# Rescheduling the pipelined attention, routing and weight-staging steps across Activation, Vector, Pool and Tensor queues

A Trainium2 kernel in raw Bass, reviewed for correctness before it was run.

## The reference

~~~python
import numpy as np
import jax
import jax.numpy as jnp
def _softmax(x, axis=-1):
    return jax.nn.softmax(x, axis=axis)
def _gelu(x):
    return jax.nn.gelu(x, approximate=True)
def _silu(x):
    return jax.nn.silu(x)
def _sigmoid(x):
    return jax.nn.sigmoid(x)
def _layernorm(x, axis=-1, eps=1e-05):
    m = jnp.mean(x, axis=axis, keepdims=True)
    v = jnp.var(x, axis=axis, keepdims=True)
    return (x - m) / jnp.sqrt(v + eps)
def _scatter_add(tgt, idx, src, axis=0):
    return tgt.at[idx].add(src)
def _segment_sum(src, seg, n):
    return jax.ops.segment_sum(src, seg, n)
kernel_name = 'mk_seq_preln_d1_jaxref_r8_e18716'
def setup_inputs(seed: int=0):
    np.random.seed(seed)
    _w = jnp.asarray
    def _L0_attn_setup():
        import jax, jax.numpy as jnp
        import numpy as np
        B, N, E = (4, 512, 256)
        H_DIM = 256
        HEADS = 16
        DH = H_DIM // HEADS
        LN_EPS = 1e-05
        def _heads(t):
            b, n, _ = t.shape
            return t.reshape(b, n, HEADS, DH).transpose(0, 2, 1, 3)
        def _layernorm(x, g, b):
            mu = jnp.mean(x, axis=-1, keepdims=True)
            var = jnp.mean(jnp.square(x - mu), axis=-1, keepdims=True)
            return (x - mu) * jax.lax.rsqrt(var + LN_EPS) * g + b
        key = jax.random.key(seed)
        ks = jax.random.split(key, 10)
        s = 1.0 / np.sqrt(E)
        so = 1.0 / np.sqrt(H_DIM)
        return {'x': jax.random.normal(ks[0], (B, N, E), jnp.float32), 'Wqk': jax.random.normal(ks[1], (E, H_DIM), jnp.float32) * s, 'bqk': jnp.zeros((H_DIM,), jnp.float32), 'Wv': jax.random.normal(ks[2], (E, H_DIM), jnp.float32) * s, 'bv': jnp.zeros((H_DIM,), jnp.float32), 'Wu': jax.random.normal(ks[3], (E, H_DIM), jnp.float32) * s, 'bu': jnp.zeros((H_DIM,), jnp.float32), 'Wo': jax.random.normal(ks[4], (H_DIM, E), jnp.float32) * so, 'bo': jnp.zeros((E,), jnp.float32), 'ln_g': jnp.ones((H_DIM,), jnp.float32), 'ln_b': jnp.zeros((H_DIM,), jnp.float32)}
    _L0_attn_in = _L0_attn_setup()
    def _L0_ffn_setup():
        import jax, jax.numpy as jnp
        import numpy as np
        NUM_EXPERTS = 8
        TOP_K = 2
        EMB = 256
        MLP = 512
        B, S = (4, 128)
        key = jax.random.key(seed)
        ks = jax.random.split(key, 5)
        scale_x = 1.0
        return {'x': jax.random.normal(ks[0], (B, S, EMB), dtype=jnp.float32), 'gate_kernel': jax.random.normal(ks[1], (EMB, NUM_EXPERTS), dtype=jnp.float32) / np.sqrt(EMB), 'w0_kernel': jax.random.normal(ks[2], (NUM_EXPERTS, EMB, MLP), dtype=jnp.float32) / np.sqrt(EMB), 'w1_kernel': jax.random.normal(ks[3], (NUM_EXPERTS, EMB, MLP), dtype=jnp.float32) / np.sqrt(EMB), 'wo_kernel': jax.random.normal(ks[4], (NUM_EXPERTS, MLP, EMB), dtype=jnp.float32) / np.sqrt(MLP)}
    _L0_ffn_in = _L0_ffn_setup()
    _d = {'L0_attn_x': _L0_attn_in['x'], 'L0_attn_Wqk': _L0_attn_in['Wqk'], 'L0_attn_bqk': _L0_attn_in['bqk'], 'L0_attn_Wv': _L0_attn_in['Wv'], 'L0_attn_bv': _L0_attn_in['bv'], 'L0_attn_Wu': _L0_attn_in['Wu'], 'L0_attn_bu': _L0_attn_in['bu'], 'L0_attn_Wo': _L0_attn_in['Wo'], 'L0_attn_bo': _L0_attn_in['bo'], 'L0_attn_ln_g': _L0_attn_in['ln_g'], 'L0_attn_ln_b': _L0_attn_in['ln_b'], 'L0_ffn_gate_kernel': _L0_ffn_in['gate_kernel'], 'L0_ffn_w0_kernel': _L0_ffn_in['w0_kernel'], 'L0_ffn_w1_kernel': _L0_ffn_in['w1_kernel'], 'L0_ffn_wo_kernel': _L0_ffn_in['wo_kernel']}
    _x0 = _d['L0_attn_x']
    _d['L0_attn_x'] = jax.random.normal(jax.random.fold_in(jax.random.key(seed), 1), (4, 512, 256), dtype=_x0.dtype)
    del _x0
    return _d
def reference(L0_attn_x, L0_attn_Wqk, L0_attn_bqk, L0_attn_Wv, L0_attn_bv, L0_attn_Wu, L0_attn_bu, L0_attn_Wo, L0_attn_bo, L0_attn_ln_g, L0_attn_ln_b, L0_ffn_gate_kernel, L0_ffn_w0_kernel, L0_ffn_w1_kernel, L0_ffn_wo_kernel):
    def _L0_attn_ref(x, Wqk, bqk, Wv, bv, Wu, bu, Wo, bo, ln_g, ln_b):
        import jax, jax.numpy as jnp
        import numpy as np
        B, N, E = (4, 512, 256)
        H_DIM = 256
        HEADS = 16
        DH = H_DIM // HEADS
        LN_EPS = 1e-05
        def _heads(t):
            b, n, _ = t.shape
            return t.reshape(b, n, HEADS, DH).transpose(0, 2, 1, 3)
        def _layernorm(x, g, b):
            mu = jnp.mean(x, axis=-1, keepdims=True)
            var = jnp.mean(jnp.square(x - mu), axis=-1, keepdims=True)
            return (x - mu) * jax.lax.rsqrt(var + LN_EPS) * g + b
        q = x @ Wqk + bqk
        k = x @ Wqk + bqk
        v = jax.nn.silu(x @ Wv + bv)
        u = jax.nn.silu(x @ Wu + bu)
        q = jax.nn.elu(_heads(q))
        kh = jax.nn.elu(_heads(k))
        vh = _heads(v)
        kv = jnp.einsum('bhnd,bhne->bhde', kh, vh)
        out = jnp.einsum('bhnd,bhde->bhne', q, kv)
        out = out.transpose(0, 2, 1, 3).reshape(x.shape[0], x.shape[1], H_DIM)
        out = _layernorm(out, ln_g, ln_b)
        out = u * out
        return out @ Wo + bo
    def _L0_ffn_ref(x, gate_kernel, w0_kernel, w1_kernel, wo_kernel):
        import jax, jax.numpy as jnp
        import numpy as np
        NUM_EXPERTS = 8
        TOP_K = 2
        EMB = 256
        MLP = 512
        B, S = (4, 128)
        gate_logits = jnp.einsum('bsd,de->bse', x, gate_kernel)
        top_k_weights, top_k_indices = jax.lax.top_k(gate_logits, TOP_K)
        top_k_weights = jax.nn.softmax(top_k_weights.astype(jnp.float32), axis=-1).astype(x.dtype)
        one_hot = jax.nn.one_hot(top_k_indices, NUM_EXPERTS, dtype=x.dtype)
        combine = jnp.einsum('bsk,bske->bse', top_k_weights, one_hot)
        h0 = jnp.einsum('bsd,edm->bsem', x, w0_kernel)
        h1 = jnp.einsum('bsd,edm->bsem', x, w1_kernel)
        inter = jax.nn.silu(h0) * h1
        out = jnp.einsum('bse,bsem,emd->bsd', combine, inter, wo_kernel)
        return out
    x = L0_attn_x
    x = x + _L0_attn_ref(_layernorm(x, axis=-1), L0_attn_Wqk, L0_attn_bqk, L0_attn_Wv, L0_attn_bv, L0_attn_Wu, L0_attn_bu, L0_attn_Wo, L0_attn_bo, L0_attn_ln_g, L0_attn_ln_b)
    x = x + _L0_ffn_ref(_layernorm(x, axis=-1), L0_ffn_gate_kernel, L0_ffn_w0_kernel, L0_ffn_w1_kernel, L0_ffn_wo_kernel)
    return x
_drawn_inputs = setup_inputs
def setup_inputs(seed=0):
    import zlib
    import numpy as np
    out = dict(_drawn_inputs(seed))
    spreads = {'L0_attn_bqk': (0.0, 0.1),
     'L0_attn_bv': (0.0, 0.1),
     'L0_attn_bu': (0.0, 0.1),
     'L0_attn_bo': (0.0, 0.1),
     'L0_attn_ln_g': (1.0, 0.2),
     'L0_attn_ln_b': (0.0, 0.1)}
    factors = {}
    for name, (base, spread) in spreads.items():
        noise = np.random.default_rng([zlib.crc32(name.encode()), seed]).standard_normal(out[name].shape)
        drawn = base * np.exp(spread * noise) if base else spread * noise
        out[name] = jnp.asarray(drawn.astype(out[name].dtype))
    for name, factor in factors.items():
        out[name] = (out[name] * factor).astype(out[name].dtype)
    return out
~~~

## The kernel before

This version passed the check below.

Parts that the change does not touch are left out, as marked.

~~~python
import concourse.bass as bass
from concourse import mybir
from contextlib import ExitStack
def linear_attention_then_top2_moe(nc, x, Wqk, bqk, Wv, bv, Wu, bu, Wo, bo, ln_g, ln_b, gate, w0, w1, wo, out):
    f32, f16, bf16, i32 = mybir.dt.float32, mybir.dt.float16, mybir.dt.bfloat16, mybir.dt.int32
    ALU, ACT, AX = mybir.AluOpType, mybir.ActivationFunctionType, mybir.AxisListType
    P = 128
    T, E = x.shape
    EXPERTS, _, MLP = w0.shape
    TILES = T // P
    PER = 4
    GROUPS = TILES // PER
    DH = 16
    KT = E // P
    MT = MLP // P
    EPS = 1e-5
    TOP = 2
    REGION = T + P
    SPARE = EXPERTS * REGION
    BLOCKS = (TOP * T + EXPERTS * (P - 1)) // P
    XW, WW, IW = 256.0, 256.0, 64.0
    HI, LO, COMB, TOK, ROW = 0, E // 2, E, E + EXPERTS, E + 16
    CH = 1024
    NCH = 3
    EW = NCH * CH
    sent = nc.dram_tensor("sent", (SPARE + P, ROW), f32).ap()
    ctx = ExitStack()
    with ctx:
        def sb(name, shape, dt):
            return ctx.enter_context(nc.sbuf_tensor(name, shape, dt))
        def pb(name, shape, dt):
            return ctx.enter_context(nc.psum_tensor(name, shape, dt))
        def sem(name):
            return ctx.enter_context(nc.semaphore(name))
# ... lines 35 to 55 left out
        BC = 4 * E // P
# ... lines 57 to 76 left out
        QR = 8
# ... lines 78 to 84 left out
        on = sb("on", [P, 2, E], f32)
        onT = sb("onT", [P, KT * P], f32)
        yT = sb("yT", [P, 2, KT * P], f32)
        x2 = sb("x2", [P, PER, E], f32)
# ... lines 89 to 93 left out
        zT = sb("zT", [P, KT * P], f32)
        rows = sb("rows", [P, QR, ROW], f32)
        lg = sb("lg", [P, PER, EXPERTS], f32)
        lg2 = sb("lg2", [P, PER, EXPERTS], f32)
        same = sb("same", [P, PER, EXPERTS], f32)
        first = sb("first", [P, PER, EXPERTS], f32)
        oh0 = sb("oh0", [P, PER, EXPERTS], f32)
        oh1 = sb("oh1", [P, PER, EXPERTS], f32)
# ... lines 102 to 108 left out
        k0 = sb("k0", [P, PER], f32)
        dm = sb("dm", [P, PER], f32)
        ex = sb("ex", [P, PER], f32)
        p0 = sb("p0", [P, PER], f32)
        p1 = sb("p1", [P, PER], f32)
        place = sb("place", [P, PER, EXPERTS], f32)
        slots = sb("slots", [P, TOP, PER], f32)
        slots_i = sb("slots_i", [P, 3, TOP, PER], i32)
        count = sb("count", [P, EXPERTS], f32)
        nblk = sb("nblk", [P, EXPERTS], f32)
# ... lines 119 to 124 left out
        def cut(words):
            at[0] += words
            return room[:, at[0] - words:at[0]]
        SL = 4
        blk = [cut(ROW) for _ in range(SL)]
# ... lines 130 to 147 left out
        pQT = pXT
        pO = [bank[5][:, 0:E]] * (TILES - PER) + [bank[n][:, 0:E] for n in range(PER)]
        pYT = bank[5][:, E:2 * E]
        pW = bank[6][:, 0:E]
        pZT = bank[7][:, 0:E]
# ... lines 153 to 169 left out
        s_gb = sem("s_gb")
        s_gbh = sem("s_gbh")
        s_stage = [sem(f"s_stage{n}") for n in range(NCH)]
        s_whi = sem("s_whi")
# ... lines 174 to 198 left out
        s_rs2 = sem("s_rs2")
        s_nm2 = sem("s_nm2")
        s_on = sem("s_on")
        s_onT = sem("s_onT")
        s_y = sem("s_y")
        s_YT = sem("s_YT")
        s_W = sem("s_W")
        s_x2 = sem("s_x2")
# ... lines 207 to 219 left out
        s_meta = sem("s_meta")
        s_dm = sem("s_dm")
        s_ex = sem("s_ex")
        s_chosen = sem("s_chosen")
        s_sofar = sem("s_sofar")
        s_place = sem("s_place")
        s_R = sem("s_R")
        s_slots = sem("s_slots")
        s_sent = [sem(f"s_sent{n}") for n in range(QR)]
        s_store = [sem(f"s_store{n}") for n in range(PER)]
        s_spare = sem("s_spare")
# ... lines 231 to 248 left out
        block = ctx.enter_context(nc.Block())
        CONST_STEPS = 19
        def weights_of(part, e, c0_, n):
            return part[:, bass.ds(e, 1), c0_:c0_ + n].rearrange("p a n -> p (a n)")
        def chunk_source(e, c):
            return (w0, w1, wo)[c][e, :, :].rearrange("(k p) n -> p k n", p=P)
        def chunk_view(c):
            w = MLP if c < 2 else E
            return stage[:, c, :].rearrange("p (k n) -> p k n", n=w)
        GROUP = [(0, 4), (4, 4), (8, 4), (12, 2), (14, 2)]
        FIRST_STEP, STEPS = -1, TILES + 13
        NCHUNK = NCH * EXPERTS
        def live(i):
            return 0 <= i < TILES
        def chunks_of(i):
            early, late = [2] * 5 + [1] * 9, NCHUNK - 19
            if i < len(early) - 1:
                return range(sum(early[:i + 1]), sum(early[:i + 2]))
            k = i - TILES - 2
            return [NCHUNK - late + k] if 0 <= k < late else []
        def stats_of(i):
            j = i - 5
            return [j] if 0 <= j < TILES - PER else list(range(j, TILES)) if j == TILES - PER else []
        def routed(i, lag):
            for n, (t0, nt) in enumerate(GROUP):
                if t0 + nt - 1 == i - lag:
                    return n
            return None
        def group_of(tile):
            return max(n for n, (t0, _) in enumerate(GROUP) if t0 <= tile)
        @block.sync
        def _(sp):
            def load_x(g):
                sp.dma_start(xall[:, PER * g:PER * g + PER, :],
                             x[P * PER * g:P * PER * (g + 1), :].rearrange("(t p) e -> p t e", p=P)).then_inc(s_xin[g], 16)
# ... lines 284 to 293 left out
            for i in range(FIRST_STEP, STEPS):
                for n in chunks_of(i):
                    if n + NCH < NCHUNK:
                        sp.wait_ge(s_wlo, n + 1)
                        sp.dma_start(chunk_view(n % NCH), chunk_source((n + NCH) // NCH, n % NCH))\
                          .then_inc(s_stage[n % NCH], 16)
                if i == 2:
                    sp.wait_ge(s_const, CONST_STEPS)
                    sp.dma_start(sent[SPARE:SPARE + P, :], padrows[:, :]).then_inc(s_spare, 16)
                    sp.dma_start(out[T:T + P, :], padrows[:, 0:E]).then_inc(s_spare, 16)
                if live(i - 8):
# ... lines 305 to 307 left out
            for e in range(EXPERTS // 2, EXPERTS):
                off = sp.value_load(padoff_i[0:1, e:e + 1], min_val=0, max_val=SPARE - P)
                sp.dma_start(sent[bass.ds(off, P), :], padrows[:, :]).then_inc(s_padS, 16)
            sp.wait_ge(s_table, 1)
            sp.wait_ge(s_padS, 16 * (EXPERTS // 2))
            sp.wait_ge(s_padA, 16 * (EXPERTS // 2))
            sp.wait_ge(s_spare, 32)
            for n in range(QR):
                sp.wait_ge(s_sent[n], 16 * TOP * TILES // QR)
            def load(j, slot):
                off = sp.value_load(boff_i[0:1, bass.ds(j, 1)], min_val=0, max_val=SPARE)
                sp.dma_start(blk[slot], sent[bass.ds(off, P), :]).then_inc(s_blk[slot], 16)
            for j in range(SL):
                load(j, j)
# ... lines 322 to 330 left out
        def _(pool):
# ... lines 332 to 361 left out
            g.iota(region0[:], [[0, PER], [REGION, EXPERTS]], base=0, channel_multiplier=0,
                   allow_small_or_imprecise_dtypes=True).then_inc(s_const, 1)
            g.iota(thresholds[:], [[0, EXPERTS], [P, TILES]], base=0, channel_multiplier=0,
                   allow_small_or_imprecise_dtypes=True).then_inc(s_const, 1)
            g.iota(blockno[:], [[1, BLOCKS], [0, EXPERTS]], base=0, channel_multiplier=0,
                   allow_small_or_imprecise_dtypes=True).then_inc(s_const, 1)
            g.iota(block128[:], [[P, BLOCKS]], base=0, channel_multiplier=0,
                   allow_small_or_imprecise_dtypes=True).then_inc(s_const, 1)
            g.iota(tokno[:], [[P, TILES]], base=0, channel_multiplier=1).then_inc(s_const, 1)
            g.memset(padrows[:], 0.0).then_inc(s_const, 1)
            pool.wait_ge(s_const, 17)
            g.iota(padrows[:, TOK:TOK + 1].bitcast(i32), [[0, 1]], base=T, channel_multiplier=1).then_inc(s_const, 1)
            g.memset(rows[:, :, TOK + 1:ROW], 0.0).then_inc(s_const, 1)
            def send(i, c):
                for n, (t0, nt) in enumerate(GROUP):
                    k = i - (t0 + nt + 11)
                    if 0 <= k < nt:
                        pool.wait_ge(s_slots, n + 1)
                        g.indirect_dma_start(sent, bass.IndirectOffsetOnAxis(slots_i[:, n % 3, c, k:k + 1], 0),
                                             rows[:, (t0 + k) % QR, :], None).then_inc(s_sent[(t0 + k) % QR], 16)
            for i in range(0, STEPS):
                if 0 <= i < GROUPS - 1:
                    ln1_scale(i + 1)
                if live(i - 8):
                    n = (i - 8) % 2
                    pool.wait_ge(s_mv3, i - 7)
                    g.tensor_scalar(ve3[:, n:n + 1], mv3[:, n, 1:2], 1.0, EPS, ALU.mult, ALU.add).then_inc(s_ve3, 1)
                    pool.wait_ge(s_ve3, i - 7)
                    g.tensor_tensor(rs3[:, n:n + 1], ve3[:, n:n + 1], neghalf[:, 0:1], ALU.pow).then_inc(s_rs3, 1)
                send(i, 0)
                js = stats_of(i)
                if js:
                    w, n = slice(js[0] % QR, js[0] % QR + len(js)), len(js)
                    pool.wait_ge(s_mv2, js[-1] + 1)
                    g.tensor_scalar(ve2[:, w], mv2[:, w, 1], 1.0, EPS, ALU.mult, ALU.add).then_inc(s_ve2, n)
                    pool.wait_ge(s_ve2, js[-1] + 1)
                    g.tensor_tensor(rs2[:, w], ve2[:, w], neghalf[:, 0:n], ALU.pow).then_inc(s_rs2, n)
                    pool.wait_ge(s_rs2, js[-1] + 1)
                    if n == 1:
                        g.tensor_scalar(nm2[:, w], mv2[:, w, 0], rs2[:, w], -1.0, ALU.mult, ALU.mult).then_inc(s_nm2, 1)
                    else:
                        g.tensor_tensor(ve2[:, w], mv2[:, w, 0], rs2[:, w], ALU.mult).then_inc(s_ve2, n)
                        pool.wait_ge(s_ve2, js[-1] + 1 + n)
                        g.tensor_scalar(nm2[:, w], ve2[:, w], -1.0, 1.0, ALU.mult, ALU.mult).then_inc(s_nm2, n)
                send(i, 1)
            for n in range(PER):
                pool.wait_ge(s_store[n], 16 * TILES // PER)
            pool.wait_ge(s_spare, 32)
            def add_block(j, slot, head):
                pool.wait_ge(s_ys, j + 1)
                if not head:
                    pool.wait_ge(s_added, 16 * j)
                pool.nop(nofuse=True)
                g.indirect_dma_start(out, bass.IndirectOffsetOnAxis(blk[slot][:, TOK:TOK + 1].bitcast(i32), 0),
                                     ys[slot], None, compute_op=ALU.add).then_inc(s_added, 16)
            add_block(0, 0, True)
            with pool.Fori(0, (BLOCKS - 3) // SL) as k:
# ... lines 419 to 423 left out
        def _(act):
            a = nc.scalar
            for src, lo_ in ((Wqk, 0), (Wv, E), (Wu, 2 * E)):
                act.dma_start(wcat[:, :, lo_:lo_ + E], src.rearrange("(k p) n -> p k n", p=P)).then_inc(s_wA, 16)
            act.dma_start(wout[:], Wo.rearrange("(k p) n -> p k n", p=P)).then_inc(s_wB, 16)
            act.dma_start(gatew[:], gate.rearrange("(k p) n -> p k n", p=P)).then_inc(s_wB, 16)
            for k in range(KT):
                for dst, src in ((gamma, ln_g), (beta, ln_b)):
                    act.dma_start(dst[:, k:k + 1], src[k * P:(k + 1) * P].rearrange("(p a) -> p a", a=1)).then_inc(s_gb, 16)
            act.wait_ge(s_const, 5)
            a.activation(warm[:], neghalf[:, 0:1], ACT.Exp).then_inc(s_warm, 1)
            def chunk_high(n):
                act.wait_ge(s_stage[n % NCH], 16 * (n // NCH + 1))
                a.activation(w_hi[:, n // NCH, n % NCH * CH:n % NCH * CH + CH], stage[:, n % NCH, :], ACT.Copy,
                             scale=WW).then_inc(s_whi, 1)
            for i in range(FIRST_STEP, STEPS):
                if live(i - 9):
                    if i - 9 >= QR:
                        act.wait_ge(s_sent[(i - 9) % QR], 16 * TOP)
                    act.wait_ge(s_z, i - 8)
                    a.activation(rows[:, (i - 9) % QR, HI:HI + E // 2].bitcast(f16), z[:, (i - 9) % 2, :], ACT.Copy,
                                 scale=XW).then_inc(s_hi, 1)
                if live(i):
                    act.wait_ge(s_Q, i + 1)
                    a.activation(eq[:, i % 2, :], pQ[i % 2], ACT.Exp).then_inc(s_exp, 1)
                if live(i - 9):
                    act.wait_ge(s_ZT, i - 8)
                    a.activation(zT[:], pZT, ACT.Copy).then_inc(s_zT, 1)
                if live(i - 1):
                    act.wait_ge(s_QT, i)
                    a.activation(qT[:, (i - 1) % QR, :], pQT[(i - 1) % 2], ACT.Copy).then_inc(s_qT, 1)
                if live(i - 6):
                    j = i - 6
                    act.wait_ge(s_nm2, j + 1)
                    a.activation(on[:, i % 2, :], pO[j], ACT.Identity, scale=rs2[:, j % QR:j % QR + 1],
                                 bias=nm2[:, j % QR:j % QR + 1]).then_inc(s_on, 1)
                if live(i + 1):
                    act.wait_ge(s_rs1, 3 * ((i + 1) // PER + 1))
                    a.activation(xn[:, (i + 1) % 2, :], xall[:, i + 1, :], ACT.Identity, scale=rs1[:, i + 1:i + 2],
                                 bias=nm1[:, i + 1:i + 2]).then_inc(s_xn, 1)
                if live(i - 6):
                    if i == 6:
                        act.wait_ge(s_gbh, 2)
                    else:
                        act.wait_ge(s_y, i - 6)
                    act.wait_ge(s_YT, i - 5)
                    for k in range(KT):
                        a.activation(onT[:, k * P:(k + 1) * P], pYT[:, k * P:(k + 1) * P], ACT.Identity,
                                     scale=gamma[:, k:k + 1], bias=beta[:, k:k + 1]).then_inc(s_onT, 1)
                if live(i):
                    act.wait_ge(s_VU, i + 1)
                    a.activation(th[:, i % 2, :], pVU[i % 2], ACT.Tanh, scale=0.5).then_inc(s_tanh, 1)
                if live(i + 1):
                    act.wait_ge(s_XT, i + 2)
                    a.activation(xT[:, (i + 1) % 2, :, :].rearrange("p k t -> p (k t)"), pXT[(i + 1) % 2], ACT.Copy)\
                     .then_inc(s_xT, 1)
                n = routed(i, 10)
                if n is not None:
                    act.wait_ge(s_dm, n + 1)
                    a.activation(ex[:, 0:GROUP[n][1]], dm[:, 0:GROUP[n][1]], ACT.Exp).then_inc(s_ex, 1)
                for n in chunks_of(i):
                    chunk_high(n)
            act.wait_ge(s_warm, 1)
            a.activation(warm[:], neghalf[:, 0:1], ACT.Silu).then_inc(s_warm, 1)
            act.wait_ge(s_padoff, 1)
            for e in range(EXPERTS // 2):
                off = act.value_load(padoff_i[0:1, e:e + 1], min_val=0, max_val=SPARE - P)
                act.dma_start(sent[bass.ds(off, P), :], padrows[:, :]).then_inc(s_padA, 16)
            def step(j, par):
                act.wait_ge(s_H0, j + 1)
                a.activation(sil[par], pH0[par], ACT.Silu, scale=1.0 / (XW * WW)).then_inc(s_sil, 1)
                act.wait_ge(s_IT, j + 1)
                a.activation(ih[par].rearrange("p k t -> p (k t)"), pIT, ACT.Copy).then_inc(s_ih, 1)
            step(0, 0)
            with act.Fori(0, (BLOCKS - 3) // SL) as k:
                for r in range(SL):
                    step(SL * k + 1 + r, (1 + r) % 2)
# ... lines 501 to 503 left out
        def _(dve):
            v = nc.vector
            def ln1_stats(grp):
# ... lines 507 to 512 left out
                dve.wait_ge(s_mv1, PER * grp + PER)
                v.tensor_scalar(ve1[:, PER * grp:PER * grp + PER], mv1[:, PER * grp:PER * grp + PER, 1], EPS, None,
                                ALU.add).then_inc(s_ve1, 1)
            ln1_stats(0)
# ... lines 517 to 529 left out
            dve.wait_ge(s_gb, 16 * 2 * KT)
            v.tensor_scalar(gamma[:], gamma[:], 0.5, None, ALU.mult).then_inc(s_gbh, 1)
            v.tensor_scalar(beta[:], beta[:], 0.5, None, ALU.mult).then_inc(s_gbh, 1)
            dve.wait_ge(s_fill, 3)
            def chunk_low(n):
# ... lines 535 to 543 left out
            def wide(small, nt):
                return small.unsqueeze(2).to_broadcast([P, nt, EXPERTS])
            def route_best(n):
                nt = GROUP[n][1]
                w = slice(0, nt)
                link(v.tensor_reduce(m0[:, w], lg[:, w], AX.X, ALU.max))
                link(v.tensor_tensor(same[:, w], lg[:, w], wide(m0[:, w], nt), ALU.is_equal))
                link(v.tensor_tensor(first[:, w], same[:, w], desc[:, w], ALU.mult))
                link(v.tensor_reduce(k0[:, w], first[:, w], AX.X, ALU.max))
                v.tensor_tensor(oh0[:, w], first[:, w], wide(k0[:, w], nt), ALU.is_equal).then_inc(s_oh, 1)
            def route_second(n):
                nt = GROUP[n][1]
                w = slice(0, nt)
                dve.wait_ge(s_oh, 2 * n + 1)
                link(v.scalar_tensor_tensor(lg2[:, w], oh0[:, w], -3.0e38, lg[:, w], ALU.mult, ALU.add))
                link(v.tensor_reduce(m1[:, w], lg2[:, w], AX.X, ALU.max))
                v.tensor_tensor(dm[:, w], m1[:, w], m0[:, w], ALU.subtract).then_inc(s_dm, 1)
                link(v.tensor_tensor(same[:, w], lg2[:, w], wide(m1[:, w], nt), ALU.is_equal))
                link(v.tensor_tensor(first[:, w], same[:, w], desc[:, w], ALU.mult))
                link(v.tensor_reduce(k0[:, w], first[:, w], AX.X, ALU.max))
                v.tensor_tensor(oh1[:, w], first[:, w], wide(k0[:, w], nt), ALU.is_equal).then_inc(s_oh, 1)
            def route_count(n):
                nt = GROUP[n][1]
                dve.wait_ge(s_oh, 2 * n + 2)
                v.tensor_tensor(chosen[:, n % 2, 0:nt], oh0[:, 0:nt], oh1[:, 0:nt], ALU.add).then_inc(s_chosen, 1)
# ... lines 569 to 572 left out
            def route_weights(n):
                t0, nt = GROUP[n]
                w = slice(0, nt)
                r = slice(t0 % QR, t0 % QR + nt)
                dve.wait_ge(s_ex, n + 1)
                link(v.tensor_scalar(dm[:, w], ex[:, w], 1.0, None, ALU.add))
                link(v.reciprocal(p0[:, w], dm[:, w]))
                v.tensor_tensor(c0[:, w], oh0[:, w], wide(p0[:, w], nt), ALU.mult)
                link(v.tensor_tensor(p1[:, w], ex[:, w], p0[:, w], ALU.mult))
                link(v.tensor_tensor(c1[:, w], oh1[:, w], wide(p1[:, w], nt), ALU.mult))
                v.tensor_tensor(rows[:, r, COMB:COMB + EXPERTS], c0[:, w], c1[:, w], ALU.add)
                v.tensor_copy(rows[:, r, TOK].bitcast(i32), tokno[:, t0:t0 + nt]).then_inc(s_meta, 1)
            def route_places(n):
                nt = GROUP[n][1]
                w = slice(0, nt)
                if n >= 3:
                    for t in range(GROUP[n - 3][0], sum(GROUP[n - 3])):
                        dve.wait_ge(s_sent[t % QR], 16 * TOP * (t // QR + 1))
                dve.wait_ge(s_meta, n + 1)
                dve.wait_ge(s_R, n + 1)
# ... lines 593 to 598 left out
                link(v.tensor_reduce(slots[:, 1, w], c1[:, w], AX.X, ALU.add))
                v.tensor_copy(slots_i[:, n % 3, :, w], slots[:, :, w]).then_inc(s_slots, 1)
            def take_stats(i):
                for j in stats_of(i):
                    dve.wait_ge(s_O, j + 1)
                    v.bn_stats(st2[:, j % QR, :], pO[j]).then_inc(s_st2, 1)
                for j in stats_of(i):
                    dve.wait_ge(s_st2, j + 1)
                    v.bn_aggr(mv2[:, j % QR, :], st2[:, j % QR, :]).then_inc(s_mv2, 1)
            for i in range(0, STEPS):
                best = routed(i, 10)
                places = routed(i, 11)
                if i == 1:
                    dve.wait_ge(s_const, CONST_STEPS)
                if live(i - 10):
                    dve.wait_ge(s_G, i - 9)
                    t0 = GROUP[group_of(i - 10)][0]
                    v.tensor_copy(lg[:, i - 10 - t0, :], pG).then_inc(s_lg, 1)
                if live(i - 8):
                    if i - 8 >= PER:
                        dve.wait_ge(s_store[(i - 8) % PER], 16 * ((i - 8) // PER))
                    dve.wait_ge(s_W, i - 7)
                    n = routed(i - 1, 11)
                    if n is not None:
                        dve.wait_ge(s_R, n + 1)
                    v.tensor_tensor(x2[:, (i - 8) % PER, :], pW, xall[:, i - 8, :], ALU.add).then_inc(s_x2, 1)
# ... lines 625 to 627 left out
                if live(i - 9):
                    dve.wait_ge(s_hi, i - 8)
                    r = (i - 9) % QR
                    v.scalar_tensor_tensor(rows[:, r, LO:LO + E // 2].bitcast(f16), z[:, (i - 9) % 2, :], XW,
                                           rows[:, r, HI:HI + E // 2].bitcast(f16), ALU.mult, ALU.subtract).then_inc(s_lo, 1)
                if live(i - 8):
                    dve.wait_ge(s_st3, i - 7)
                    v.bn_aggr(mv3[:, i % 2, :], st3[:, i % 2, :]).then_inc(s_mv3, 1)
                if live(i):
                    dve.wait_ge(s_exp, i + 1)
                    v.tensor_scalar(eq[:, i % 2, :], eq[:, i % 2, :], 1.0, -1.0, ALU.min, ALU.add).then_inc(s_em1, 1)
                if live(i):
                    dve.wait_ge(s_em1, i + 1)
                    v.scalar_tensor_tensor(q[:, i % 2, :], pQ[i % 2], 0.0, eq[:, i % 2, :], ALU.max, ALU.add).then_inc(s_q, 1)
                if live(i - 6):
                    dve.wait_ge(s_onT, KT * (i - 5))
                    v.tensor_tensor(yT[:, i % 2, :], onT[:], uring[:, (i - 6) % 8, :], ALU.mult).then_inc(s_y, 1)
                if places is not None:
                    route_weights(places)
                if live(i - 8):
                    dve.wait_ge(s_rs3, i - 7)
                    v.tensor_scalar(z[:, i % 2, :], x2[:, (i - 8) % PER, :], mv3[:, i % 2, 0:1], rs3[:, i % 2:i % 2 + 1],
                                    ALU.subtract, ALU.mult).then_inc(s_z, 1)
                if i == TILES + 1:
                    take_stats(i)
                if best is not None:
                    dve.wait_ge(s_lg, i - 9)
                    route_best(best)
                if best is not None:
                    route_second(best)
                for n in chunks_of(i - 1):
                    chunk_low(n)
                if places == len(GROUP) - 1:
                    dve.wait_ge(s_C, 1)
                    link(v.tensor_copy(count[:], pC))
                    v.tensor_tensor(padoff_i[:], count[:], region0[:, 0, :], ALU.add).then_inc(s_padoff, 1)
                if places is not None:
                    route_places(places)
                if 0 <= i < GROUPS - 1:
                    ln1_stats(i + 1)
                if i % PER == 0 and 0 < i <= TILES:
                    dve.wait_ge(s_KV, i)
                    v.tensor_tensor(kv[:, (i // PER - 1) % 2, :], pKV, headmask[:], ALU.mult).then_inc(s_kv, 1)
                if best is not None:
                    route_count(best)
                if live(i):
                    dve.wait_ge(s_tanh, i + 1)
                    v.scalar_tensor_tensor(vv[:, i % 2, :], th[:, i % 2, 0:E], 1.0, pVU[i % 2][:, 0:E], ALU.add, ALU.mult)\
                     .then_inc(s_v, 1)
                    v.scalar_tensor_tensor(uring[:, i % 8, :], th[:, i % 2, E:2 * E], 1.0, pVU[i % 2][:, E:2 * E], ALU.add,
                                           ALU.mult).then_inc(s_u, 1)
                if i < TILES + 1:
                    take_stats(i)
            BE = [P, BLOCKS, EXPERTS]
            link(v.tensor_tensor(over, count[:].unsqueeze(2).to_broadcast([P, EXPERTS, TILES]), thresholds[:], ALU.is_gt))
            link(v.tensor_reduce(nblk[:], over, AX.X, ALU.add))
            link(v.tensor_tensor_scan(ends[:], oneE[:], nblk[:], 0.0, ALU.mult, ALU.add))
            link(v.tensor_tensor(past, ends[:].unsqueeze(1).to_broadcast(BE), blockno[:], ALU.is_le))
            link(v.tensor_reduce(bexp, past, AX.X, ALU.add))
            link(v.tensor_tensor(past2, past, nblk[:].unsqueeze(1).to_broadcast(BE), ALU.mult))
            link(v.tensor_reduce(bstart, past2, AX.X, ALU.add))
            link(v.scalar_tensor_tensor(boff, bstart, -float(P), block128[:], ALU.mult, ALU.add))
            link(v.scalar_tensor_tensor(boff, bexp, float(REGION), boff, ALU.mult, ALU.add))
            link(v.tensor_scalar(boff_i[:], boff, float(SPARE), None, ALU.min))
            link(v.tensor_scalar(bexp_i[:], bexp, float(EXPERTS - 1), None, ALU.min))
            dve.sem_inc(s_table, 1)
            def rows_turned(j, par):
                dve.wait_ge(s_XB, j + 1)
                v.tensor_copy(xb[par], pXB).then_inc(s_xb, 1)
            def step(j, slot, head, tail):
# ... lines 698 to 700 left out
                v.scalar_tensor_tensor(inter[par], pH1[par], IW / (XW * WW), sil[par], ALU.mult, ALU.mult)\
                 .then_inc(s_inter, 1)
                if not tail:
                    rows_turned(j + 1, 1 - par)
                if not head:
                    weigh(j - 1, (slot - 1) % SL)
                dve.wait_ge(s_ih, j + 1)
# ... lines 708 to 710 left out
            def weigh(j, slot):
                e = dve.value_load(bexp_i[0:1, bass.ds(j, 1)], min_val=0, max_val=EXPERTS - 1)
                dve.wait_ge(s_Y, j + 1)
                v.tensor_scalar(ys[slot], pY[slot % 2], blk[slot][:, bass.ds(COMB + e, 1)], 1.0 / (IW * WW),
                                ALU.mult, ALU.mult).then_inc(s_ys, 1)
            rows_turned(0, 0)
# ... lines 717 to 721 left out
            step(BLOCKS - 1, (BLOCKS - 1) % SL, False, True)
            weigh(BLOCKS - 1, (BLOCKS - 1) % SL)
        @block.tensor
        def _(pe):
            m = nc.tensor
            pe.wait_ge(s_const, 7)
            def turn(dst, src, done):
                for k in range(KT):
                    mm = m.transpose(dst[:, k * P:(k + 1) * P], src[:, k * P:(k + 1) * P], ident[:])
                mm.then_inc(done, 1)
            def project(dst, lhs, w, c0_, n, done):
                m.matmul(dst, ones16[0:3, :], bias3[:, c0_:c0_ + n], start=True, stop=False)
                for k in range(KT):
                    mm = m.matmul(dst, lhs[:, k, :], w[:, k, :], start=False, stop=(k == KT - 1))
                mm.then_inc(done, 1)
            for i in range(FIRST_STEP, STEPS):
                if live(i):
                    pe.wait_ge(s_xT, i + 1)
                    if i == 0:
                        pe.wait_ge(s_wA, 48)
                        pe.wait_ge(s_bias3, 48)
                        pe.wait_ge(s_fill, 1)
                    project(pQ[i % 2], xT[:, i % 2], wcat[:, :, 0:E], 0, E, s_Q)
                if live(i - 9):
                    pe.wait_ge(s_z, i - 8)
                    if live(i - 10):
                        pe.wait_ge(s_lg, i - 9)
                    turn(pZT, z[:, (i - 9) % 2, :], s_ZT)
                if live(i - 1):
                    pe.wait_ge(s_q, i)
                    turn(pQT[(i - 1) % 2], q[:, (i - 1) % 2, :], s_QT)
                if live(i):
                    if i >= 2:
                        pe.wait_ge(s_u, i - 1)
                    project(pVU[i % 2][:, 0:E], xT[:, i % 2], wcat[:, :, E:2 * E], E, E, s_V)
                if live(i - 6):
                    pe.wait_ge(s_on, i - 5)
                    turn(pYT, on[:, i % 2, :], s_YT)
                if live(i):
                    for c in range(KT):
                        dst = pVU[i % 2][:, E + c * P:E + (c + 1) * P]
                        c0_ = 2 * E + c * P
                        m.matmul(dst, bias3[:, c0_:c0_ + P], ones16[0:3, :], start=True, stop=False)
                        for k in range(KT):
                            mm = m.matmul(dst, wcat[:, k, c0_:c0_ + P], xT[:, i % 2, k, :], start=False, stop=(k == KT - 1))
                    mm.then_inc(s_VU, 1)
                if live(i + 1):
                    pe.wait_ge(s_xn, i + 2)
                    if live(i - 1):
                        pe.wait_ge(s_qT, i)
                    turn(pXT[(i + 1) % 2], xn[:, (i + 1) % 2, :], s_XT)
                if live(i - 1):
                    j = i - 1
# ... lines 775 to 782 left out
                for j in stats_of(i):
# ... lines 784 to 789 left out
                    elif j >= 1:
                        pe.wait_ge(s_onT, KT * j)
                    for k in range(KT):
                        kc = slice(k * P, (k + 1) * P)
                        mm = m.matmul(pO[j][:, kc], qT[:, j % QR, kc], kv[:, j // PER % 2, kc], start=True, stop=True)
                    mm.then_inc(s_O, 1)
                if live(i - 7):
                    if i == 7:
                        pe.wait_ge(s_wB, 32)
                    pe.wait_ge(s_y, i - 6)
                    if live(i - 8):
                        pe.wait_ge(s_x2, i - 7)
                    n = routed(i - 1, 11)
                    if n is not None:
                        pe.wait_ge(s_place, n + 1)
                    project(pW, yT[:, (i - 7) % 2, :].rearrange("p (k t) -> p k t", t=P), wout, 3 * E, E, s_W)
                n = routed(i, 11)
                if n == 0:
                    pe.wait_ge(s_const, CONST_STEPS)
                if n is not None:
                    nt = GROUP[n][1]
                    pe.wait_ge(s_chosen, n + 1)
                    if n > 0:
                        pe.wait_ge(s_sofar, n)
                    if not live(i - 7):
                        pe.wait_ge(s_x2, TILES)
                    m.matmul(pR[:, 0:nt * EXPERTS], before[:], chosen[:, n % 2, 0:nt].rearrange("p t e -> p (t e)"),
# ... lines 817 to 823 left out
                    mm.then_inc(s_R, 1)
                if n == len(GROUP) - 1:
                    pe.wait_ge(s_sofar, n + 1)
                    m.matmul(pC, ones16[:], sofar[:, len(GROUP) % 2], start=True, stop=True).then_inc(s_C, 1)
                if live(i - 9):
                    pe.wait_ge(s_zT, i - 8)
# ... lines 830 to 838 left out
            def three(dst, pairs, done):
                last = len(pairs) * 3 - 1
                n = 0
                for hi, lo_, wh, wl in pairs:
# ... lines 843 to 859 left out
            def down(j, slot):
                par = slot % 2
                e = pe.value_load(bexp_i[0:1, bass.ds(j, 1)], min_val=0, max_val=EXPERTS - 1)
                pe.wait_ge(s_il, j + 1)
                three(pY[par], [(ih[par][:, k, :], il[par][:, k, :], weights_of(w_hi, e, 2 * CH + k * E, E),
                                 weights_of(w_lo, e, 2 * CH + k * E, E)) for k in range(MT)], s_Y)
            def step(j, slot, uses, head, tail):
                e = pe.value_load(bexp_i[0:1, bass.ds(j, 1)], min_val=0, max_val=EXPERTS - 1)
                up(j, slot, e)
                if not tail:
                    turn_rows(j + 1, (slot + 1) % SL, uses)
                if not head:
                    down(j - 1, (slot - 1) % SL)
                turn_inter(j, slot)
# ... lines 874 to 883 left out
_INS = ['x', 'Wqk', 'bqk', 'Wv', 'bv', 'Wu', 'bu', 'Wo', 'bo', 'ln_g', 'ln_b']
_FFN = ['gate_kernel', 'w0_kernel', 'w1_kernel', 'wo_kernel']
def kernel(**inputs):
# ... lines 887 to 892 left out
    for name in ['L0_attn_' + n for n in _INS] + ['L0_ffn_' + n for n in _FFN]:
# ... lines 894 to 898 left out
        args.append(nc.dram_tensor("in_" + name, a.shape, _mybir.dt.from_np(a.dtype), kind="ExternalInput").ap())
    out = nc.dram_tensor("out_0", (batch * seq + 128, width), _mybir.dt.float32, kind="ExternalOutput").ap()
    linear_attention_then_top2_moe(nc, *args, out)
    r = _run(nc, [arrays], core_ids=[0])
    return r.results[0]["out_0"][:batch * seq].reshape(batch, seq, width)
~~~

## The change

The change rebalances the software-pipelined main loop. The 24 expert-weight chunks are spread almost evenly over the steps. In the drain steps the layer-norm, transpose and widen work of the last tiles moves to the front of the ScalarE and TensorE queues. The routing exponential moves one step later, next to the step that uses it, and the expert-count add moves earlier in the VectorE step. Scatters of the last routing groups go out two tiles per step, so that the mixture-of-experts phase can begin sooner.

~~~diff
--- before.py
+++ after.py
@@ -260,13 +260,11 @@
         NCHUNK = NCH * EXPERTS
         def live(i):
             return 0 <= i < TILES
         def chunks_of(i):
-            early, late = [2] * 5 + [1] * 9, NCHUNK - 19
-            if i < len(early) - 1:
-                return range(sum(early[:i + 1]), sum(early[:i + 2]))
-            k = i - TILES - 2
-            return [NCHUNK - late + k] if 0 <= k < late else []
+            each = [2] + [1] * 12 + [0] * 2 + [1] * 10
+            assert sum(each) == NCHUNK
+            return range(sum(each[:i + 1]), sum(each[:i + 2]))
         def stats_of(i):
             j = i - 5
             return [j] if 0 <= j < TILES - PER else list(range(j, TILES)) if j == TILES - PER else []
         def routed(i, lag):
@@ -373,13 +371,15 @@
             g.iota(padrows[:, TOK:TOK + 1].bitcast(i32), [[0, 1]], base=T, channel_multiplier=1).then_inc(s_const, 1)
             g.memset(rows[:, :, TOK + 1:ROW], 0.0).then_inc(s_const, 1)
             def send(i, c):
                 for n, (t0, nt) in enumerate(GROUP):
-                    k = i - (t0 + nt + 11)
-                    if 0 <= k < nt:
+                    per = 1 if t0 < 2 * PER else 2
+                    first = per * (i - (t0 + nt + 11))
+                    if 0 <= first < nt:
                         pool.wait_ge(s_slots, n + 1)
-                        g.indirect_dma_start(sent, bass.IndirectOffsetOnAxis(slots_i[:, n % 3, c, k:k + 1], 0),
-                                             rows[:, (t0 + k) % QR, :], None).then_inc(s_sent[(t0 + k) % QR], 16)
+                        for k in range(first, first + per):
+                            g.indirect_dma_start(sent, bass.IndirectOffsetOnAxis(slots_i[:, n % 3, c, k:k + 1], 0),
+                                                 rows[:, (t0 + k) % QR, :], None).then_inc(s_sent[(t0 + k) % QR], 16)
             for i in range(0, STEPS):
                 if 0 <= i < GROUPS - 1:
                     ln1_scale(i + 1)
                 if live(i - 8):
@@ -435,9 +435,27 @@
             def chunk_high(n):
                 act.wait_ge(s_stage[n % NCH], 16 * (n // NCH + 1))
                 a.activation(w_hi[:, n // NCH, n % NCH * CH:n % NCH * CH + CH], stage[:, n % NCH, :], ACT.Copy,
                              scale=WW).then_inc(s_whi, 1)
+            def normalise(i):
+                if live(i - 6):
+                    j = i - 6
+                    act.wait_ge(s_nm2, j + 1)
+                    a.activation(on[:, i % 2, :], pO[j], ACT.Identity, scale=rs2[:, j % QR:j % QR + 1],
+                                 bias=nm2[:, j % QR:j % QR + 1]).then_inc(s_on, 1)
+            def widen(i):
+                if live(i - 6):
+                    if i == 6:
+                        act.wait_ge(s_gbh, 2)
+                    else:
+                        act.wait_ge(s_y, i - 6)
+                    act.wait_ge(s_YT, i - 5)
+                    for k in range(KT):
+                        a.activation(onT[:, k * P:(k + 1) * P], pYT[:, k * P:(k + 1) * P], ACT.Identity,
+                                     scale=gamma[:, k:k + 1], bias=beta[:, k:k + 1]).then_inc(s_onT, 1)
             for i in range(FIRST_STEP, STEPS):
+                if i > TILES + 1:
+                    normalise(i)
                 if live(i - 9):
                     if i - 9 >= QR:
                         act.wait_ge(s_sent[(i - 9) % QR], 16 * TOP)
                     act.wait_ge(s_z, i - 8)
@@ -445,43 +463,35 @@
                                  scale=XW).then_inc(s_hi, 1)
                 if live(i):
                     act.wait_ge(s_Q, i + 1)
                     a.activation(eq[:, i % 2, :], pQ[i % 2], ACT.Exp).then_inc(s_exp, 1)
+                if i > TILES + 1:
+                    widen(i)
                 if live(i - 9):
                     act.wait_ge(s_ZT, i - 8)
                     a.activation(zT[:], pZT, ACT.Copy).then_inc(s_zT, 1)
+                n = routed(i, 11)
+                if n is not None:
+                    act.wait_ge(s_dm, n + 1)
+                    a.activation(ex[:, 0:GROUP[n][1]], dm[:, 0:GROUP[n][1]], ACT.Exp).then_inc(s_ex, 1)
                 if live(i - 1):
                     act.wait_ge(s_QT, i)
                     a.activation(qT[:, (i - 1) % QR, :], pQT[(i - 1) % 2], ACT.Copy).then_inc(s_qT, 1)
-                if live(i - 6):
-                    j = i - 6
-                    act.wait_ge(s_nm2, j + 1)
-                    a.activation(on[:, i % 2, :], pO[j], ACT.Identity, scale=rs2[:, j % QR:j % QR + 1],
-                                 bias=nm2[:, j % QR:j % QR + 1]).then_inc(s_on, 1)
+                if i <= TILES + 1:
+                    normalise(i)
                 if live(i + 1):
                     act.wait_ge(s_rs1, 3 * ((i + 1) // PER + 1))
                     a.activation(xn[:, (i + 1) % 2, :], xall[:, i + 1, :], ACT.Identity, scale=rs1[:, i + 1:i + 2],
                                  bias=nm1[:, i + 1:i + 2]).then_inc(s_xn, 1)
-                if live(i - 6):
-                    if i == 6:
-                        act.wait_ge(s_gbh, 2)
-                    else:
-                        act.wait_ge(s_y, i - 6)
-                    act.wait_ge(s_YT, i - 5)
-                    for k in range(KT):
-                        a.activation(onT[:, k * P:(k + 1) * P], pYT[:, k * P:(k + 1) * P], ACT.Identity,
-                                     scale=gamma[:, k:k + 1], bias=beta[:, k:k + 1]).then_inc(s_onT, 1)
+                if i <= TILES + 1:
+                    widen(i)
                 if live(i):
                     act.wait_ge(s_VU, i + 1)
                     a.activation(th[:, i % 2, :], pVU[i % 2], ACT.Tanh, scale=0.5).then_inc(s_tanh, 1)
                 if live(i + 1):
                     act.wait_ge(s_XT, i + 2)
                     a.activation(xT[:, (i + 1) % 2, :, :].rearrange("p k t -> p (k t)"), pXT[(i + 1) % 2], ACT.Copy)\
                      .then_inc(s_xT, 1)
-                n = routed(i, 10)
-                if n is not None:
-                    act.wait_ge(s_dm, n + 1)
-                    a.activation(ex[:, 0:GROUP[n][1]], dm[:, 0:GROUP[n][1]], ACT.Exp).then_inc(s_ex, 1)
                 for n in chunks_of(i):
                     chunk_high(n)
             act.wait_ge(s_warm, 1)
             a.activation(warm[:], neghalf[:, 0:1], ACT.Silu).then_inc(s_warm, 1)
@@ -641,8 +651,10 @@
                     v.scalar_tensor_tensor(q[:, i % 2, :], pQ[i % 2], 0.0, eq[:, i % 2, :], ALU.max, ALU.add).then_inc(s_q, 1)
                 if live(i - 6):
                     dve.wait_ge(s_onT, KT * (i - 5))
                     v.tensor_tensor(yT[:, i % 2, :], onT[:], uring[:, (i - 6) % 8, :], ALU.mult).then_inc(s_y, 1)
+                if best is not None:
+                    route_count(best)
                 if places is not None:
                     route_weights(places)
                 if live(i - 8):
                     dve.wait_ge(s_rs3, i - 7)
@@ -667,10 +679,8 @@
                     ln1_stats(i + 1)
                 if i % PER == 0 and 0 < i <= TILES:
                     dve.wait_ge(s_KV, i)
                     v.tensor_tensor(kv[:, (i // PER - 1) % 2, :], pKV, headmask[:], ALU.mult).then_inc(s_kv, 1)
-                if best is not None:
-                    route_count(best)
                 if live(i):
                     dve.wait_ge(s_tanh, i + 1)
                     v.scalar_tensor_tensor(vv[:, i % 2, :], th[:, i % 2, 0:E], 1.0, pVU[i % 2][:, 0:E], ALU.add, ALU.mult)\
                      .then_inc(s_v, 1)
@@ -733,16 +743,22 @@
                 m.matmul(dst, ones16[0:3, :], bias3[:, c0_:c0_ + n], start=True, stop=False)
                 for k in range(KT):
                     mm = m.matmul(dst, lhs[:, k, :], w[:, k, :], start=False, stop=(k == KT - 1))
                 mm.then_inc(done, 1)
+            def turn_y(i):
+                if live(i - 6):
+                    pe.wait_ge(s_on, i - 5)
+                    turn(pYT, on[:, i % 2, :], s_YT)
             for i in range(FIRST_STEP, STEPS):
                 if live(i):
                     pe.wait_ge(s_xT, i + 1)
                     if i == 0:
                         pe.wait_ge(s_wA, 48)
                         pe.wait_ge(s_bias3, 48)
                         pe.wait_ge(s_fill, 1)
                     project(pQ[i % 2], xT[:, i % 2], wcat[:, :, 0:E], 0, E, s_Q)
+                if i > TILES + 1:
+                    turn_y(i)
                 if live(i - 9):
                     pe.wait_ge(s_z, i - 8)
                     if live(i - 10):
                         pe.wait_ge(s_lg, i - 9)
@@ -753,11 +769,10 @@
                 if live(i):
                     if i >= 2:
                         pe.wait_ge(s_u, i - 1)
                     project(pVU[i % 2][:, 0:E], xT[:, i % 2], wcat[:, :, E:2 * E], E, E, s_V)
-                if live(i - 6):
-                    pe.wait_ge(s_on, i - 5)
-                    turn(pYT, on[:, i % 2, :], s_YT)
+                if i <= TILES + 1:
+                    turn_y(i)
                 if live(i):
                     for c in range(KT):
                         dst = pVU[i % 2][:, E + c * P:E + (c + 1) * P]
                         c0_ = 2 * E + c * P
~~~

## The check

The check is the build for the chip, then a run in the instruction-level simulator with its race detector on. The run must end, and the outputs must be finite and agree with the reference within bounds. The ways it can end:

A. it passes
B. a data race: two accesses to the same memory (SBUF, PSUM or DRAM) that nothing orders, a PSUM bank conflict among them
C. a semaphore race: a wait that different increments can meet, or an increment or clear that is not ordered with a wait and can change what the wait sees
D. deadlock or hang: instructions wait on each other for ever, whether the build finds the cycle, the simulator stops, or the run times out
E. NaN or inf turns up in an output or on the way
F. wrong values: finite, but they differ from the reference by more than the check allows
G. a read of memory that was never written or still holds another tile's data, or an access out of bounds
H. the build refuses the kernel: no space, an operand or instruction that the hardware rules do not allow, or a check of the builder such as low-precision accumulation
I. the chip stops the program with an error

## The review, before the run

**Routing on VectorE (least trusted).** `best = routed(i, 10)` is unchanged, and so is the place of `route_best(best)` and `route_second(best)`: after the `z` write and the `i == TILES + 1` statistics. The call `route_count(best)` moves from after those two to before `route_weights(places)`, directly behind the `yT` multiply. So within one step the VectorE queue now holds `route_count(n)`, then `route_best(n)`, then `route_second(n)`, all for the same `n`.

`route_count(n)` opens with `dve.wait_ge(s_oh, 2 * n + 2)`. In the code shown, the only increments of `s_oh` are the `oh0` write in `route_best` and the `oh1` write in `route_second`, one each per group. The omitted lines cannot plausibly hold others: the exact waits `2 * n + 1` and `2 * n + 2` were tight in the version that passed.

With numbers: `GROUP[0] = (0, 4)`, so `routed(i, 10)` first gives 0 at `i = 13`. No routing has run before that step, so `s_oh` is 0. VectorE waits for 2, and both increments lie behind that wait in its own in-order queue. No other engine raises `s_oh`, so the wait can never be met.

The other queues then run dry:
- Pool at `i = 13` has `stats_of(13) = [8]` and waits `s_mv2 >= 9`. That comes from `take_stats(13)`, at the end of the stuck VectorE step.
- PE at `i = 14` waits `s_z >= 6`. VectorE writes that `z` at `i = 13`, behind the wait.
- ScalarE at `i = 14` waits for the same `s_z >= 6` before its `rows` write.

This is the unsatisfiable set of waits that the Trainium skill's "Debugging Trainium Hangs" names first among causes. Calling `route_count(places)` there would have been met, since both one-hots are finished a step earlier.

**Chunk schedule: safe.** `each` sums to 2 + 12 + 0 + 10 = 24 = `NCHUNK`, so the assertion holds. At `i = -1` the range is 0..2, and beyond `i = 23` it is empty. SP, ScalarE and VectorE all use the same function. VectorE uses `chunks_of(i - 1)` from `i = 0`, so it covers every chunk. Stage reuse is still held by `s_wlo` and `s_stage`.

**Scatter: safe in itself.**
- Group 2 has `first = 2 * (i - 23)`, which sends tiles 0,1 then 2,3. Groups 3 and 4 send both tiles in one step.
- Each tile still raises `s_sent[t % QR]` once per choice, so the totals `16 * TOP * TILES // QR` are unchanged.
- `s_slots >= n + 1` still precedes the sends.

**`normalise`, `widen`, `turn_y`: safe.**
- The conditions `i > TILES + 1` and `i <= TILES + 1` are complementary, so each tile runs once on each engine.
- For `i = 18..21` (tiles 12..15), Pool produces `nm2` at `i = 17`.
- `turn_y(18)` needs only `s_on`, which ScalarE now raises at the head of its step. `widen(18)` needs `s_y >= 12`, from VectorE step 17. No cycle appears.

**Exponential at lag 11: safe.** `dm` is written by `route_second` one step earlier. It is next overwritten in `route_weights`, after `s_ex >= n + 1`. `ex` is next written for the following group, at least two steps later and behind that group's `s_dm`.

**Races before the hang.** Up to `i = 13` only the chunk timing differs from the passing version, and its semaphores are unchanged. The drain reordering begins at `i = 18`, the moved exponential at 14 and the scatters at 15. None of them can produce an earlier race or a wrong value.

**Build rules, shapes, numerics.** No operand, dtype, shape or arithmetic changes.

Chances: A 2%, B 1%, C 1%, D 94%, E 0.5%, F 0.5%, G 0.5%, H 0.5%, I 0%.

Forecast: D

## The result

The version deadlocked.

~~~text
DeadlockException: Deadlock detected!
simulate(): machine quiescent with 34 timeline(s) still parked — deadlock:
  core 0 I-1063: parked on SemWait { wait: SyncWait { sync_type: semaphore, id: 155, ant_name: Some("s_z"), wait_mode: sem_ge_imm, wait_value: Some(6), wait_reg: None }, receive_overhead_ns: 8 }
  core 0 I-1065: parked on DeviceAcquire { device: Engine { engine: Activation, component: WAIT_STAGE }, role: OTHER, parts: DeviceParts { mask: 65535, mode: 0 } }
  core 0 I-1067: parked on DeviceAcquire { device: Engine { engine: Activation, component: WAIT_STAGE }, role: OTHER, parts: DeviceParts { mask: 65535, mode: 0 } }
  core 0 I-1069: parked on DeviceAcquire { device: Engine { engine: Activation, component: WAIT_STAGE }, role: OTHER, parts: DeviceParts { mask: 65535, mode: 0 } }
  core 0 I-1071: parked on DeviceAcquire { device: Engine { engine: Activation, component: WAIT_STAGE }, role: OTHER, parts: DeviceParts { mask: 65535, mode: 0 } }
  core 0 I-1073: parked on DeviceAcquire { device: Engine { engine: Activation, component: WAIT_STAGE }, role: OTHER, parts: DeviceParts { mask: 65535, mode: 0 } }
  core 0 I-1075: parked on DeviceAcquire { device: Engine { engine: Activation, component: WAIT_STAGE }, role: OTHER, parts: DeviceParts { mask: 65535, mode: 0 } }
  core 0 I-1077: parked on DeviceAcquire { device: Engine { engine: Activation, component: WAIT_STAGE }, role: OTHER, parts: DeviceParts { mask: 65535, mode: 0 } }
  core 0 I-111: parked on SemWait { wait: SyncWait { sync_type: semaphore, id: 118, ant_name: Some("s_wlo"), wait_mode: sem_ge_imm, wait_value: Some(15), wait_reg: None }, receive_overhead_ns: 0 }
  core 0 I-1638: parked on SemWait { wait: SyncWait { sync_type: semaphore, id: 163, ant_name: Some("s_oh"), wait_mode: sem_ge_imm, wait_value: Some(2), wait_reg: None }, receive_overhead_ns: 7 }
  core 0 I-1640: parked on DeviceAcquire { device: Engine { engine: DVE, component: WAIT_STAGE }, role: OTHER, parts: DeviceParts { mask: 65535, mode: 0 } }
  core 0 I-1642: parked on DeviceAcquire { device: Engine { engine: DVE, component: WAIT_STAGE }, role: OTHER, parts: DeviceParts { mask: 65535, mode: 0 } }
  core 0 I-1644: parked on DeviceAcquire { device: Engine { engine: DVE, component: WAIT_STAGE }, role: OTHER, parts: DeviceParts { mask: 65535, mode: 0 } }
  core 0 I-1646: parked on DeviceAcquire { device: Engine { engine: DVE, component: WAIT_STAGE }, role: OTHER, parts: DeviceParts { mask: 65535, mode: 0 } }
[cut]
~~~

## The repair

A later version passed the same check. Against the failing version:

~~~diff
--- before.py
+++ after.py
@@ -646,33 +646,33 @@
                 if live(i):
                     dve.wait_ge(s_exp, i + 1)
                     v.tensor_scalar(eq[:, i % 2, :], eq[:, i % 2, :], 1.0, -1.0, ALU.min, ALU.add).then_inc(s_em1, 1)
                 if live(i):
                     dve.wait_ge(s_em1, i + 1)
                     v.scalar_tensor_tensor(q[:, i % 2, :], pQ[i % 2], 0.0, eq[:, i % 2, :], ALU.max, ALU.add).then_inc(s_q, 1)
                 if live(i - 6):
                     dve.wait_ge(s_onT, KT * (i - 5))
                     v.tensor_tensor(yT[:, i % 2, :], onT[:], uring[:, (i - 6) % 8, :], ALU.mult).then_inc(s_y, 1)
-                if best is not None:
-                    route_count(best)
-                if places is not None:
-                    route_weights(places)
                 if live(i - 8):
                     dve.wait_ge(s_rs3, i - 7)
                     v.tensor_scalar(z[:, i % 2, :], x2[:, (i - 8) % PER, :], mv3[:, i % 2, 0:1], rs3[:, i % 2:i % 2 + 1],
                                     ALU.subtract, ALU.mult).then_inc(s_z, 1)
                 if i == TILES + 1:
                     take_stats(i)
                 if best is not None:
                     dve.wait_ge(s_lg, i - 9)
                     route_best(best)
                 if best is not None:
                     route_second(best)
+                if best is not None:
+                    route_count(best)
+                if places is not None:
+                    route_weights(places)
                 for n in chunks_of(i - 1):
                     chunk_low(n)
                 if places == len(GROUP) - 1:
                     dve.wait_ge(s_C, 1)
                     link(v.tensor_copy(count[:], pC))
                     v.tensor_tensor(padoff_i[:], count[:], region0[:, 0, :], ALU.add).then_inc(s_padoff, 1)
                 if places is not None:
                     route_places(places)
                 if 0 <= i < GROUPS - 1:
~~~

## Which parts matter

Each of these was run through the same check:

- only the part of the repair at lines 655 to 658 (from `if best is not None:`) of the failing version: deadlocked, as before
- only the part of the repair at lines 670 to 670 (from `for n in chunks_of(i - 1):`) of the failing version: deadlocked, as before

## Why

**The fault.** The change moved `route_count(best)` up, to stand right behind the `yT` multiply. It left the producers where they were, further down the same VectorE step:

`route_best(best)` and then `route_second(best)`.

All three act on the same group, because `best = routed(i, 10)`. `route_count(n)` begins with `dve.wait_ge(s_oh, 2 * n + 2)`. In the code shown, `s_oh` is raised only by the `oh0` write that ends `route_best` and the `oh1` write that ends `route_second`.

**Order in the queue.** The waiter is `route_count(0)`. The holders are `route_best(0)` and `route_second(0)`, which come later in the same in-order VectorE queue. The waiter therefore waits for instructions that cannot be reached until it has finished.

**Numbers.** `GROUP[0] = (0, 4)` ends at tile 3, so `routed(i, 10)` first gives 0 at `i = 13`. No routing has run before then, so `s_oh` is 0 and the wait is for 2. The tool shows `"s_oh"` with `wait_value: Some(2)`, and instructions parked behind it on the `DVE` `WAIT_STAGE`. Among the waits shown, 2 can only be `route_count(0)`, since `route_second` waits for `2 * n + 1`.

**The other parked lines follow.**
- `s_z` at 6: VectorE writes the sixth `z` at `i = 13`, behind the stuck wait. ScalarE asks for it at `i = 14` with `act.wait_ge(s_z, i - 8)`. The seven lines after it are parked on the `Activation` `WAIT_STAGE`.
- `s_wlo` at 15: this fits SP's `sp.wait_ge(s_wlo, n + 1)` with `n = 14`. With the new list, chunk 14 belongs to `i = 14`, and VectorE would run `chunk_low(14)` at `i = 15`. The increments stand in lines left out.

**The repair.** It deletes both early calls, `route_count(best)` and `route_weights(places)`, and puts both after `route_second(best)`. The two increments of `s_oh` now precede the wait in the queue, so the wait can be met. That cures the order; no wait was removed or weakened.

**The runs of parts.** Neither half is enough.
- With only the deletion, neither routine is called at all, so nothing shown raises `s_chosen` or `s_meta`. By the code, VectorE would stop in `route_places` and PE at `pe.wait_ge(s_chosen, n + 1)`.
- With only the insertion, the early `route_count(best)` is still there and meets the same wait.

Both runs deadlocked; their messages are not shown, so these two stopping places are read from the code.

**What is not tied to the fault.** The chunk list, the paired scatters, `normalise`, `widen`, `turn_y` and the exponential at lag 11 all stay in the repaired version, which passed.

By the code, moving `route_weights` should not be needed. It waits on `s_ex`, never on `s_oh`, and `places` is set at steps 14, 18, 22, 24 and 26, while `best` is set at 13, 17, 21, 23 and 25. No run separates it from `route_count`: moving `route_count` alone was not run.

**Not settled.** The message is cut, so where PE and Pool stood is not shown.

## On a chip

Yes, the kernel would hang on a chip too (not run there). The wait and both of its increments are in one engine's program, with the wait first, and the Trainium skill's "PSUM — Partial Sum Buffer" page calls the VectorE queue strict FIFO, so nothing could step past it.

## The review in hindsight

The forecast was right, and the deciding step was listing the VectorE queue after the move: "`route_count(n)`, then `route_best(n)`, then `route_second(n)`, all for the same `n`." Setting the wait value 2 beside the only two places in the code shown that raise `s_oh`, both behind it, closed the case. The tool's `s_oh` wait at 2 and the `s_z` wait at 6 agree with it.

The review did not predict the parked `s_wlo` wait at 15, although the chunk list it checked gives it. It also placed Pool at `s_mv2 >= 9` and PE at `s_z >= 6`; the printed message neither shows nor contradicts these, since it is cut.

The parts called safe (chunks, scatters, drain reordering, the later exponential) all remain in the repaired version, which passed. The review's own remedy, `route_count(places)` in the early place, was not run; the repair put `route_count(best)` after its producers instead.

## What to carry to other kernels

When a call is moved within one engine's program, find every semaphore it waits on and every increment of that semaphore. If the increments that satisfy the wait sit later in the same in-order queue, the engine stops at the first trip that reaches the wait, and other engines' waits may be no more than consequences. In a pipelined loop, check which lag the call's argument uses: within one engine's queue, a consumer may stand before its producer in the step only if it takes an earlier trip's item. In a long list of parked instructions, look for the wait whose only increments lie behind it in its own queue.
